# Rework of context placement, transpose and gram scheduling, zero fills and the PSUM homes of the last tiles in the lookup-and-interaction tower

A Trainium2 kernel in raw Bass, reviewed for correctness before it was run.

## The reference

~~~python
import numpy as np
import jax
import jax.numpy as jnp
def _softmax(x, axis=-1):
    return jax.nn.softmax(x, axis=axis)
def _gelu(x):
    return jax.nn.gelu(x, approximate=True)
def _silu(x):
    return jax.nn.silu(x)
def _sigmoid(x):
    return jax.nn.sigmoid(x)
def _layernorm(x, axis=-1, eps=1e-05):
    m = jnp.mean(x, axis=axis, keepdims=True)
    v = jnp.var(x, axis=axis, keepdims=True)
    return (x - m) / jnp.sqrt(v + eps)
def _scatter_add(tgt, idx, src, axis=0):
    return tgt.at[idx].add(src)
def _segment_sum(src, seg, n):
    return jax.ops.segment_sum(src, seg, n)
kernel_name = 'mk_dlrm_tower_d1_rec_r8_cc8c44'
def setup_inputs(seed: int=0):
    np.random.seed(seed)
    _w = jnp.asarray
    def _rec_inputs():
        import jax
        import jax.numpy as jnp
        _tk = jax.random.key(seed)
        dense_ctx = jax.random.normal(jax.random.fold_in(_tk, 190), (512, 16), jnp.float32)
        ids = jnp.stack([jax.random.randint(jax.random.fold_in(_tk, 200 + f), (512,), 0, v, jnp.int32) for f, v in enumerate([125000, 12500, 12500, 1250, 1000, 1250, 1000, 1000, 1000, 1250, 1250, 1000, 1000, 1250, 1250, 1000, 1250, 12500, 1250, 1250, 1000, 1000, 1250, 12500, 12500, 12500, 12500])], axis=1)
        tbl_0 = 0.05 * jax.random.normal(jax.random.fold_in(_tk, 500 + 0), (125000, 128), jnp.float32)
        tbl_1 = 0.05 * jax.random.normal(jax.random.fold_in(_tk, 500 + 1), (12500, 128), jnp.float32)
        tbl_2 = 0.05 * jax.random.normal(jax.random.fold_in(_tk, 500 + 2), (12500, 128), jnp.float32)
        tbl_3 = 0.05 * jax.random.normal(jax.random.fold_in(_tk, 500 + 3), (1250, 128), jnp.float32)
        tbl_4 = 0.05 * jax.random.normal(jax.random.fold_in(_tk, 500 + 4), (1000, 128), jnp.float32)
        tbl_5 = 0.05 * jax.random.normal(jax.random.fold_in(_tk, 500 + 5), (1250, 128), jnp.float32)
        tbl_6 = 0.05 * jax.random.normal(jax.random.fold_in(_tk, 500 + 6), (1000, 128), jnp.float32)
        tbl_7 = 0.05 * jax.random.normal(jax.random.fold_in(_tk, 500 + 7), (1000, 128), jnp.float32)
        tbl_8 = 0.05 * jax.random.normal(jax.random.fold_in(_tk, 500 + 8), (1000, 128), jnp.float32)
        tbl_9 = 0.05 * jax.random.normal(jax.random.fold_in(_tk, 500 + 9), (1250, 128), jnp.float32)
        tbl_10 = 0.05 * jax.random.normal(jax.random.fold_in(_tk, 500 + 10), (1250, 128), jnp.float32)
        tbl_11 = 0.05 * jax.random.normal(jax.random.fold_in(_tk, 500 + 11), (1000, 128), jnp.float32)
        tbl_12 = 0.05 * jax.random.normal(jax.random.fold_in(_tk, 500 + 12), (1000, 128), jnp.float32)
        tbl_13 = 0.05 * jax.random.normal(jax.random.fold_in(_tk, 500 + 13), (1250, 128), jnp.float32)
        tbl_14 = 0.05 * jax.random.normal(jax.random.fold_in(_tk, 500 + 14), (1250, 128), jnp.float32)
        tbl_15 = 0.05 * jax.random.normal(jax.random.fold_in(_tk, 500 + 15), (1000, 128), jnp.float32)
        tbl_16 = 0.05 * jax.random.normal(jax.random.fold_in(_tk, 500 + 16), (1250, 128), jnp.float32)
        tbl_17 = 0.05 * jax.random.normal(jax.random.fold_in(_tk, 500 + 17), (12500, 128), jnp.float32)
        tbl_18 = 0.05 * jax.random.normal(jax.random.fold_in(_tk, 500 + 18), (1250, 128), jnp.float32)
        tbl_19 = 0.05 * jax.random.normal(jax.random.fold_in(_tk, 500 + 19), (1250, 128), jnp.float32)
        tbl_20 = 0.05 * jax.random.normal(jax.random.fold_in(_tk, 500 + 20), (1000, 128), jnp.float32)
        tbl_21 = 0.05 * jax.random.normal(jax.random.fold_in(_tk, 500 + 21), (1000, 128), jnp.float32)
        tbl_22 = 0.05 * jax.random.normal(jax.random.fold_in(_tk, 500 + 22), (1250, 128), jnp.float32)
        tbl_23 = 0.05 * jax.random.normal(jax.random.fold_in(_tk, 500 + 23), (12500, 128), jnp.float32)
        tbl_24 = 0.05 * jax.random.normal(jax.random.fold_in(_tk, 500 + 24), (12500, 128), jnp.float32)
        tbl_25 = 0.05 * jax.random.normal(jax.random.fold_in(_tk, 500 + 25), (12500, 128), jnp.float32)
        tbl_26 = 0.05 * jax.random.normal(jax.random.fold_in(_tk, 500 + 26), (12500, 128), jnp.float32)
        _rk = jax.random.fold_in(_tk, 7)
        W_top1 = 0.0521996 * jax.random.normal(jax.random.fold_in(_tk, 801), (367, 512), jnp.float32)
        W_top2 = 0.0441942 * jax.random.normal(jax.random.fold_in(_tk, 802), (512, 256), jnp.float32)
        W_top3 = 0.0625 * jax.random.normal(jax.random.fold_in(_tk, 803), (256, 1), jnp.float32)
        b_top1 = jnp.zeros((512,), jnp.float32)
        b_top2 = jnp.zeros((256,), jnp.float32)
        return (dense_ctx, ids, tbl_0, tbl_1, tbl_2, tbl_3, tbl_4, tbl_5, tbl_6, tbl_7, tbl_8, tbl_9, tbl_10, tbl_11, tbl_12, tbl_13, tbl_14, tbl_15, tbl_16, tbl_17, tbl_18, tbl_19, tbl_20, tbl_21, tbl_22, tbl_23, tbl_24, tbl_25, tbl_26, W_top1, b_top1, W_top2, b_top2, W_top3)
    dense_ctx, ids, tbl_0, tbl_1, tbl_2, tbl_3, tbl_4, tbl_5, tbl_6, tbl_7, tbl_8, tbl_9, tbl_10, tbl_11, tbl_12, tbl_13, tbl_14, tbl_15, tbl_16, tbl_17, tbl_18, tbl_19, tbl_20, tbl_21, tbl_22, tbl_23, tbl_24, tbl_25, tbl_26, W_top1, b_top1, W_top2, b_top2, W_top3 = _rec_inputs()
    def _L0_rec_setup():
        import jax, jax.numpy as jnp
        import numpy as np
        def _tri_indices(num_feas):
            return np.array([i * num_feas + j for j in range(1, num_feas) for i in range(j)], dtype=np.int32)
        key = jax.random.key(seed)
        batch, num_feas, embed_dim = (2048, 27, 128)
        inputs = jax.random.normal(key, (batch, num_feas, embed_dim), dtype=jnp.float32)
        return {'inputs': inputs, 'num_feas': num_feas}
    _L0_rec_all = _L0_rec_setup()
    _L0_rec_in = {k: v for k, v in _L0_rec_all.items() if k in ()}
    del _L0_rec_all
    return {'dense_ctx': dense_ctx, 'ids': ids, 'tbl_0': tbl_0, 'tbl_1': tbl_1, 'tbl_2': tbl_2, 'tbl_3': tbl_3, 'tbl_4': tbl_4, 'tbl_5': tbl_5, 'tbl_6': tbl_6, 'tbl_7': tbl_7, 'tbl_8': tbl_8, 'tbl_9': tbl_9, 'tbl_10': tbl_10, 'tbl_11': tbl_11, 'tbl_12': tbl_12, 'tbl_13': tbl_13, 'tbl_14': tbl_14, 'tbl_15': tbl_15, 'tbl_16': tbl_16, 'tbl_17': tbl_17, 'tbl_18': tbl_18, 'tbl_19': tbl_19, 'tbl_20': tbl_20, 'tbl_21': tbl_21, 'tbl_22': tbl_22, 'tbl_23': tbl_23, 'tbl_24': tbl_24, 'tbl_25': tbl_25, 'tbl_26': tbl_26, 'W_top1': W_top1, 'b_top1': b_top1, 'W_top2': W_top2, 'b_top2': b_top2, 'W_top3': W_top3}
def reference(dense_ctx, ids, tbl_0, tbl_1, tbl_2, tbl_3, tbl_4, tbl_5, tbl_6, tbl_7, tbl_8, tbl_9, tbl_10, tbl_11, tbl_12, tbl_13, tbl_14, tbl_15, tbl_16, tbl_17, tbl_18, tbl_19, tbl_20, tbl_21, tbl_22, tbl_23, tbl_24, tbl_25, tbl_26, W_top1, b_top1, W_top2, b_top2, W_top3):
    import jax
    import jax.numpy as jnp
    def _L0_rec_ref(inputs, num_feas):
        import jax, jax.numpy as jnp
        import numpy as np
        def _tri_indices(num_feas):
            return np.array([i * num_feas + j for j in range(1, num_feas) for i in range(j)], dtype=np.int32)
        dot = jnp.einsum('bnd,bmd->bnm', inputs, inputs)
        idx = jnp.asarray(_tri_indices(num_feas))
        flat = dot.reshape(inputs.shape[0], num_feas * num_feas)
        return flat[:, idx]
    e = jnp.stack([tbl_0[ids[:, 0]], tbl_1[ids[:, 1]], tbl_2[ids[:, 2]], tbl_3[ids[:, 3]], tbl_4[ids[:, 4]], tbl_5[ids[:, 5]], tbl_6[ids[:, 6]], tbl_7[ids[:, 7]], tbl_8[ids[:, 8]], tbl_9[ids[:, 9]], tbl_10[ids[:, 10]], tbl_11[ids[:, 11]], tbl_12[ids[:, 12]], tbl_13[ids[:, 13]], tbl_14[ids[:, 14]], tbl_15[ids[:, 15]], tbl_16[ids[:, 16]], tbl_17[ids[:, 17]], tbl_18[ids[:, 18]], tbl_19[ids[:, 19]], tbl_20[ids[:, 20]], tbl_21[ids[:, 21]], tbl_22[ids[:, 22]], tbl_23[ids[:, 23]], tbl_24[ids[:, 24]], tbl_25[ids[:, 25]], tbl_26[ids[:, 26]]], axis=1)
    z = _L0_rec_ref(e, 27)
    z = z.reshape(z.shape[0], -1)
    h = jnp.concatenate([z, dense_ctx], axis=1)
    h = jnp.maximum(h @ W_top1 + b_top1, 0.0)
    h = jnp.maximum(h @ W_top2 + b_top2, 0.0)
    y = h @ W_top3
    return y
_drawn_inputs = setup_inputs
def setup_inputs(seed=0):
    import zlib
    import numpy as np
    out = dict(_drawn_inputs(seed))
    spreads = {'b_top1': (0.0, 0.1), 'b_top2': (0.0, 0.1)}
    factors = {}
    for name, (base, spread) in spreads.items():
        noise = np.random.default_rng([zlib.crc32(name.encode()), seed]).standard_normal(out[name].shape)
        drawn = base * np.exp(spread * noise) if base else spread * noise
        out[name] = jnp.asarray(drawn.astype(out[name].dtype))
    for name, factor in factors.items():
        out[name] = (out[name] * factor).astype(out[name].dtype)
    return out
~~~

## The kernel before

This version passed the check below.

~~~python
from contextlib import ExitStack
import concourse.bass as bass
from concourse import mybir
F32 = mybir.dt.float32
F32R = mybir.dt.float32r
I32 = mybir.dt.int32
ALU = mybir.AluOpType
ACT = mybir.ActivationFunctionType
P = 128
QUAD = 32
QUADS = P // QUAD
LOOKED_UP = [4, 6, 7, 8, 11, 12, 15, 20, 21]
ROWS_K = 125
def runs(features):
    out = []
    for n, f in enumerate(features):
        if out and out[-1][1] + out[-1][2] == f:
            out[-1][2] += 1
        else:
            out.append([n, f, 1])
    return out
def build_tower(nc, ids, ids_by_feature, dense_ctx_t, tables, W1, b1, W2, b2, W3, out):
    batch, FEATS = ids.shape
    D = tables[0].shape[1]
    TILES = batch // P
    CTX = dense_ctx_t.shape[0]
    H1, H2 = W2.shape
    H1C, H2C = H1 // P, H2 // P
    SLOTS = (FEATS - 1 + 1) // QUADS + 1
    MOVED_SLOTS = 3
    K_SLOTS = SLOTS - MOVED_SLOTS
    SHORT = QUADS * MOVED_SLOTS - 2
    GAP = QUAD - SHORT
    assert QUADS * 2 * MOVED_SLOTS - 2 <= GAP
    FIRST_SLOT = [1, 1, 0, 0]
    CTX_AT = QUADS * MOVED_SLOTS - 1
    assert CTX_AT + CTX <= QUAD
    gathered_features = [f for f in range(FEATS) if f not in LOOKED_UP]
    FGROUPS = [gathered_features[n:n + 4] for n in range(0, len(gathered_features), 4)]
    NFG = len(FGROUPS)
    NK = len(LOOKED_UP)
    CH = tables[LOOKED_UP[0]].shape[0] // ROWS_K
    SPRAY = 120
    RING = 3
    DVE_CH = CH - 1
    SG = QUADS
    UNITG = 8
    UNITS = P // (SG * UNITG)
    WIDTH = SG * (FEATS - 1)
    with ExitStack() as ctx:
        def sb(name, shape, dt=F32):
            return ctx.enter_context(nc.sbuf_tensor(name, shape, dt))
        def pb(name, shape):
            return ctx.enter_context(nc.psum_tensor(name, shape, F32))
        def sem(name):
            return ctx.enter_context(nc.semaphore(name))
        ids_sb = sb("ids_sb", [P, TILES, FEATS], I32)
        emb = sb("emb", [P, TILES, sum(map(len, FGROUPS)), D])
        embT = sb("embT", [P, TILES, P, QUAD])
        table = sb("table", [P, RING, CH, D])
        idrow = sb("idrow", [P, RING, batch], I32)
        idrel = sb("idrel", [P, 2, batch])
        hi = sb("hi", [P, 2, CH, D], F32R)
        lo = sb("lo", [P, 2, CH, D], F32R)
        onehot = sb("onehot", [P, 2, CH, batch], F32R)
        base_i = sb("base_i", [P, 1], I32)
        base_f = sb("base_f", [P, 1])
        pairs = sb("pairs", [P, 2, SLOTS, P])
        w1_sb = sb("w1_sb", [P, K_SLOTS, H1])
        w2_sb = sb("w2_sb", [P, H1C, H2])
        w3_sb = sb("w3_sb", [P, H2C])
        b1_sb = sb("b1_sb", [P, H1C])
        b2_sb = sb("b2_sb", [P, H2C])
        h1T = sb("h1T", [P, H1C, P])
        h2T = sb("h2T", [P, H2C, P])
        y_sb = sb("y_sb", [P, TILES])
        ident = sb("ident", [P, P])
        zero = sb("zero", [P, 1])
        chunk = sb("chunk", [P, 1])
        near = sb("near", [P, batch])
        tr_ps = pb("tr_ps", [P, 2, 4, P])
        gram_ps = pb("gram_ps", [P, 2, UNITG, P])
        acc = pb("acc", [P, 2, 4 * P])
        ids_loaded = sem("ids_loaded")
        table_loaded = [sem(f"table_loaded{r}") for r in range(RING)]
        gathered = [sem(f"gathered{g}") for g in range(NFG)]
        w1_zeroed = sem("w1_zeroed")
        zero_ready = sem("zero_ready")
        pads_zeroed = sem("pads_zeroed")
        ident_zero = sem("ident_zero")
        ident_ready = sem("ident_ready")
        base_i_ready = sem("base_i_ready")
        base_f_ready = sem("base_f_ready")
        idrel_ready = sem("idrel_ready")
        near_ready = sem("near_ready")
        chunk_ready = sem("chunk_ready")
        weights_loaded = sem("weights_loaded")
        w1_loaded = sem("w1_loaded")
        onehot_by_dve = sem("onehot_by_dve")
        onehot_by_act = sem("onehot_by_act")
        hi_ready = sem("hi_ready")
        lo_ready = sem("lo_ready")
        looked_up = sem("looked_up")
        vectors_out = sem("vectors_out")
        transposed = sem("transposed")
        embT_by = [sem("embT_by_dve"), sem("embT_by_act")]
        gram_done = sem("gram_done")
        pairs_by_dve = sem("pairs_by_dve")
        pairs_by_act = sem("pairs_by_act")
        rows_moved = sem("rows_moved")
        h1_done = sem("h1_done")
        relu1_by_act = sem("relu1_by_act")
        relu1_by_dve = sem("relu1_by_dve")
        h2_done = sem("h2_done")
        relu2_by_act = sem("relu2_by_act")
        relu2_by_dve = sem("relu2_by_dve")
        y_done = sem("y_done")
        y_copied = sem("y_copied")
        stored = sem("stored")
        def tr(t, groups):
            return [("transposes", t, g) for g in groups] if t < TILES else []
        STEPS = [("gram", 0, u) for u in range(UNITS)]
        for t in range(1, TILES):
            done = 0 if t == 1 else 2
            STEPS += tr(t, range(done, NFG)) + [("gram", t, 0), ("gram", t, 1)]
            if t < TILES - 1:
                STEPS += [("h1", t - 1, None), ("gram", t, 2)] + tr(t + 1, [0])
                STEPS += [("h2", t - 1, None), ("gram", t, 3)] + tr(t + 1, [1]) + [("y", t - 1, None)]
            else:
                STEPS += [("gram", t, 2), ("gram", t, 3)]
                STEPS += [(layer, n, None) for n in (t - 1, t) for layer in ("h1", "h2", "y")]
        MOVES = QUADS + 1
        def tr_index(t, g):
            return t * NFG + g
        block = ctx.enter_context(nc.Block())
        @block.sync
        def _(sp):
            def load_table(k):
                f, r = LOOKED_UP[k], k % RING
                if k >= RING:
                    sp.wait_ge(lo_ready, k - RING + 1)
                src = tables[f].rearrange("(k c) d -> k c d", c=CH)
                sp.dma_start(idrow[0:ROWS_K, r, :],
                             ids_by_feature[f].partition_broadcast(ROWS_K)).then_inc(table_loaded[r], 16)
                sp.dma_start(table[0:SPRAY, r, :, :], src[0:SPRAY, :, :]).then_inc(table_loaded[r], 16)
                sp.dma_start(table[SPRAY:ROWS_K, r, :, :], src[SPRAY:, :, :]).then_inc(table_loaded[r], 16)
            sp.dma_start(ids_sb[:, :, :], ids.rearrange("(p t) f -> p t f", t=TILES)).then_inc(ids_loaded, 16)
            for k in range(RING):
                load_table(k)
            sp.dma_start(b1_sb[:, :], b1).then_inc(weights_loaded, 16)
            sp.dma_start(b2_sb[:, :], b2).then_inc(weights_loaded, 16)
            sp.dma_start(w3_sb[:, :], W3).then_inc(weights_loaded, 16)
            for k in range(RING, NK):
                load_table(k)
            sp.wait_ge(w1_zeroed, 1)
            row = 0
            for j in range(1, FEATS):
                a, q = divmod(j + 1, QUADS)
                at = QUAD * q + (GAP if a < MOVED_SLOTS else 0)
                sp.dma_start(w1_sb[at:at + j, a if a < MOVED_SLOTS else a - MOVED_SLOTS, :],
                             W1[row:row + j, :]).then_inc(w1_loaded, 16)
                row += j
            sp.dma_start(w1_sb[CTX_AT:CTX_AT + CTX, 0, :], W1[row:row + CTX, :]).then_inc(w1_loaded, 16)
            sp.dma_start(w2_sb[:, :, :], W2.rearrange("(c k) n -> k c n", k=P)).then_inc(weights_loaded, 16)
            for t in range(TILES):
                sp.wait_ge(pairs_by_dve, UNITS * (t + 1))
                sp.wait_ge(pairs_by_act, UNITS * (t + 1))
                if t > 0:
                    sp.wait_ge(rows_moved, 16 * MOVES * t)
                for q in range(QUADS):
                    sp.dma_start(pairs[QUAD * q + GAP:QUAD * (q + 1), t % 2, FIRST_SLOT[q] + MOVED_SLOTS:2 * MOVED_SLOTS, :],
                                 pairs[QUAD * q:QUAD * q + SHORT, t % 2, FIRST_SLOT[q]:MOVED_SLOTS, :],
                                 ).then_inc(rows_moved, 16)
                sp.dma_start(pairs[CTX_AT:CTX_AT + CTX, t % 2, MOVED_SLOTS, :],
                             dense_ctx_t[:, t, :]).then_inc(rows_moved, 16)
            sp.wait_ge(y_copied, 1)
            sp.dma_start(out.rearrange("(p t) o -> p (t o)", t=TILES), y_sb[:, :]).then_inc(stored, 16)
            sp.wait_ge(stored, 16)
        @block.gpsimd
        def _(pool):
            nc.gpsimd.iota(base_i[:, :], pattern=[[0, 1]], base=0, channel_multiplier=-CH).then_inc(base_i_ready, 1)
            nc.gpsimd.memset(ident[:, :], 0.0).then_inc(ident_zero, 1)
            pool.wait_ge(ident_zero, 1)
            nc.gpsimd.affine_select(out=ident[:, :], in_=ident[:, :], compare_op=ALU.not_equal, fill=1.0,
                                    base=0, pattern=[[-1, P]], channel_multiplier=1).then_inc(ident_ready, 1)
            pool.wait_ge(ids_loaded, 16)
            for t in range(TILES):
                n = 0
                for g, group in enumerate(FGROUPS):
                    if t > 0:
                        pool.wait_ge(gathered[g], 16 * len(group) * t)
                    for f in group:
                        pool.indirect_dma_start(emb[:, t, n, :], None, tables[f],
                                                bass.IndirectOffsetOnAxis(ids_sb[:, t, f:f + 1], 0),
                                                ).then_inc(gathered[g], 16)
                        n += 1
        @block.tensor
        def _(pe):
            def transposes(t, g):
                n = tr_index(t, g)
                pe.wait_ge(gathered[g], 16 * len(FGROUPS[g]) * (t + 1))
                if n >= 2:
                    pe.wait_ge(embT_by[n % 2], n // 2)
                first = sum(map(len, FGROUPS[:g]))
                for k in range(len(FGROUPS[g])):
                    last = nc.tensor.transpose(tr_ps[:, n % 2, k, :], emb[:, t, first + k, :], ident[:, :])
                last.then_inc(transposed, 1)
            def look_up(k):
                b = k % 2
                pe.wait_ge(hi_ready, k + 1)
                if k >= 2:
                    pe.wait_ge(vectors_out, k - 1)
                for c in range(CH):
                    if c < DVE_CH:
                        pe.wait_ge(onehot_by_dve, DVE_CH * k + c + 1)
                    else:
                        pe.wait_ge(onehot_by_act, k + 1)
                    nc.tensor.matmul(acc[:, b, :], hi[0:ROWS_K, b, c, :], onehot[0:ROWS_K, b, c, :],
                                     start=(c == 0), stop=False)
                pe.wait_ge(lo_ready, k + 1)
                for c in range(CH):
                    last = nc.tensor.matmul(acc[:, b, :], lo[0:ROWS_K, b, c, :], onehot[0:ROWS_K, b, c, :],
                                            start=False, stop=(c == CH - 1))
                last.then_inc(looked_up, 1)
            def gram(t, n):
                if n == 0:
                    groups = tr_index(t + 1, 0)
                    pe.wait_ge(embT_by[0], -(-groups // 2))
                    pe.wait_ge(embT_by[1], groups // 2)
                u = UNITS * t + n
                if u >= 2:
                    pe.wait_ge(pairs_by_dve, u - 1)
                    pe.wait_ge(pairs_by_act, u - 1)
                for g in range(UNITG):
                    p0 = SG * (UNITG * n + g)
                    last = nc.tensor.matmul(gram_ps[:, u % 2, g, 0:WIDTH], embT[:, t, p0:p0 + SG, :],
                                            embT[:, t, p0:p0 + SG, 1:FEATS], start=True, stop=True)
                last.then_inc(gram_done, 1)
            def h1(t):
                pe.wait_ge(pairs_by_dve, UNITS * (t + 1))
                pe.wait_ge(pairs_by_act, UNITS * (t + 1))
                pe.wait_ge(w1_loaded, 16 * FEATS)
                pe.wait_ge(rows_moved, 16 * MOVES * (t + 1))
                for n in range(H1C):
                    for a in range(K_SLOTS):
                        last = nc.tensor.matmul(acc[:, n // 2, P * (n % 2):P * (n % 2 + 1)],
                                                w1_sb[:, a, P * n:P * (n + 1)], pairs[:, t % 2, a + MOVED_SLOTS, :],
                                                start=(a == 0), stop=(a == K_SLOTS - 1))
                    if n % 2 == 1:
                        last.then_inc(h1_done, 1)
            def h2(t):
                pe.wait_ge(weights_loaded, 16 * 4)
                pe.wait_ge(relu1_by_act, t + 1)
                pe.wait_ge(relu1_by_dve, t + 1)
                for m in range(H2C):
                    for c in range(H1C):
                        last = nc.tensor.matmul(acc[:, m, 2 * P:3 * P], w2_sb[:, c, P * m:P * (m + 1)], h1T[:, c, :],
                                                start=(c == 0), stop=(c == H1C - 1))
                    last.then_inc(h2_done, 1)
            def y(t):
                pe.wait_ge(relu2_by_act, t + 1)
                pe.wait_ge(relu2_by_dve, t + 1)
                for m in range(H2C):
                    last = nc.tensor.matmul(acc[:, 1, 3 * P + t:3 * P + t + 1], h2T[:, m, :], w3_sb[:, m:m + 1],
                                            start=(m == 0), stop=(m == H2C - 1))
                last.then_inc(y_done, 1)
            pe.wait_ge(ident_ready, 1)
            for k in range(NK):
                if k >= NK - NFG:
                    transposes(0, k - (NK - NFG))
                look_up(k)
            pe.wait_ge(vectors_out, NK)
            pe.wait_ge(pads_zeroed, 1)
            for kind, t, arg in STEPS:
                if kind == "transposes":
                    transposes(t, arg)
                elif kind == "gram":
                    gram(t, arg)
                elif kind == "h1":
                    h1(t)
                elif kind == "h2":
                    h2(t)
                else:
                    y(t)
        def move_pairs(copy, t, n, s):
            view = gram_ps[QUAD * s:QUAD * (s + 1), (UNITS * t + n) % 2, :, :]
            p0 = SG * UNITG * n
            for q in range(QUADS):
                a = FIRST_SLOT[q]
                col = (FEATS - 1) * s + QUADS * a + q - 2
                src = view[:, :, col:col + QUADS * (SLOTS - 1 - a) + 1:QUADS]
                dst = pairs[QUAD * q:QUAD * (q + 1), t % 2, a:SLOTS, p0 + s:p0 + SG * UNITG:SG]
                last = copy(dst.rearrange("r a g -> r g a"), src)
            return last
        def move_vectors(copy, t, g):
            for k, f, n in runs(FGROUPS[g]):
                last = copy(embT[:, t, :, f:f + n],
                            tr_ps[:, tr_index(t, g) % 2, k:k + n, :].rearrange("d f p -> d p f"))
            return last
        @block.vector
        def _(dve):
            def transposes(t, g):
                if tr_index(t, g) % 2 == 0:
                    dve.wait_ge(transposed, tr_index(t, g) + 1)
                    move_vectors(nc.vector.tensor_copy, t, g).then_inc(embT_by[0], 1)
            nc.vector.memset(zero[:, :], 0.0).then_inc(zero_ready, 1)
            nc.vector.memset(chunk[:, :], -float(CH - 1)).then_inc(chunk_ready, 1)
            dve.wait_ge(base_i_ready, 1)
            nc.vector.tensor_copy(base_f[:, :], base_i[:, :]).then_inc(base_f_ready, 1)
            nc.vector.memset(w1_sb[:, :, :], 0.0).then_inc(w1_zeroed, 1)
            for k in range(NK):
                r, b = k % RING, k % 2
                dve.wait_ge(idrel_ready, k + 1)
                if k >= 2:
                    dve.wait_ge(looked_up, k - 1)
                for c in range(DVE_CH):
                    nc.vector.tensor_scalar(onehot[0:ROWS_K, b, c, :], idrel[0:ROWS_K, b, :], float(c), None,
                                            ALU.is_equal).then_inc(onehot_by_dve, 1)
                dve.wait_ge(hi_ready, k + 1)
                nc.vector.tensor_tensor(lo[0:ROWS_K, b, :, :], table[0:ROWS_K, r, :, :], hi[0:ROWS_K, b, :, :],
                                        ALU.subtract).then_inc(lo_ready, 1)
                if k > NK - NFG:
                    transposes(0, k - 1 - (NK - NFG))
            transposes(0, NFG - 1)
            for kind, t, arg in STEPS:
                if kind == "transposes":
                    transposes(t, arg)
                elif kind == "gram":
                    if t >= 2 and arg == 0:
                        dve.wait_ge(h1_done, 2 * (t - 1))
                    dve.wait_ge(gram_done, UNITS * t + arg + 1)
                    for s in (0, 1):
                        last = move_pairs(nc.vector.tensor_copy, t, arg, s)
                    last.then_inc(pairs_by_dve, 1)
                elif kind == "h1":
                    dve.wait_ge(weights_loaded, 16 * 4)
                    dve.wait_ge(h1_done, 2 * t + 2)
                    for n in (2, 3):
                        last = nc.vector.tensor_scalar(h1T[:, n, :], acc[:, 1, P * (n % 2):P * (n % 2 + 1)],
                                                       b1_sb[:, n:n + 1], 0.0, ALU.add, ALU.max)
                    last.then_inc(relu1_by_dve, 1)
                elif kind == "h2":
                    dve.wait_ge(h2_done, 2 * t + 2)
                    nc.vector.tensor_scalar(h2T[:, 1, :], acc[:, 1, 2 * P:3 * P], b2_sb[:, 1:2], 0.0,
                                            ALU.add, ALU.max).then_inc(relu2_by_dve, 1)
            dve.wait_ge(y_done, TILES)
            nc.vector.tensor_copy(y_sb[:, :], acc[:, 1, 3 * P:3 * P + TILES]).then_inc(y_copied, 1)
        @block.scalar
        def _(act):
            def transposes(t, g):
                if tr_index(t, g) % 2 == 1:
                    act.wait_ge(transposed, tr_index(t, g) + 1)
                    move_vectors(nc.scalar.copy, t, g).then_inc(embT_by[1], 1)
            def vectors(k):
                act.wait_ge(looked_up, k + 1)
                nc.scalar.copy(embT[:, :, :, LOOKED_UP[k]],
                               acc[:, k % 2, :].rearrange("d (t p) -> d t p", t=TILES)).then_inc(vectors_out, 1)
            act.wait_ge(base_f_ready, 1)
            for k in range(NK):
                r, b = k % RING, k % 2
                act.wait_ge(table_loaded[r], 16 * 3 * (k // RING + 1))
                if k >= 2:
                    act.wait_ge(looked_up, k - 1)
                nc.scalar.activation(idrel[0:ROWS_K, b, :], idrow[0:ROWS_K, r, :], ACT.Identity,
                                     bias=base_f[0:ROWS_K, :]).then_inc(idrel_ready, 1)
                nc.scalar.copy(hi[0:ROWS_K, b, :, :], table[0:ROWS_K, r, :, :]).then_inc(hi_ready, 1)
                act.wait_ge(idrel_ready, k + 1)
                act.wait_ge(chunk_ready, 1)
                nc.scalar.activation(near[0:ROWS_K, :], idrel[0:ROWS_K, b, :], ACT.Square,
                                     bias=chunk[0:ROWS_K, :]).then_inc(near_ready, 1)
                act.wait_ge(near_ready, k + 1)
                nc.scalar.activation(onehot[0:ROWS_K, b, CH - 1, :], near[0:ROWS_K, :], ACT.Relu,
                                     bias=1.0, scale=-1.0).then_inc(onehot_by_act, 1)
                if k == 0:
                    act.wait_ge(zero_ready, 1)
                    pads = embT[:, :, :, FEATS:QUAD].rearrange("d t p f -> d (t p) f")
                    nc.scalar.copy(pads, zero[:, :].unsqueeze(2).to_broadcast(list(pads.shape))).then_inc(pads_zeroed, 1)
                if k >= 1:
                    vectors(k - 1)
                if k > NK - NFG:
                    transposes(0, k - 1 - (NK - NFG))
            transposes(0, NFG - 1)
            vectors(NK - 1)
            for kind, t, arg in STEPS:
                if kind == "transposes":
                    transposes(t, arg)
                elif kind == "gram":
                    if t >= 2 and arg == 0:
                        act.wait_ge(h1_done, 2 * (t - 1))
                    act.wait_ge(gram_done, UNITS * t + arg + 1)
                    for s in (2, 3):
                        last = move_pairs(nc.scalar.copy, t, arg, s)
                    last.then_inc(pairs_by_act, 1)
                elif kind == "h1":
                    act.wait_ge(weights_loaded, 16 * 4)
                    act.wait_ge(h1_done, 2 * t + 1)
                    for n in (0, 1):
                        last = nc.scalar.activation(h1T[:, n, :], acc[:, 0, P * n:P * (n + 1)], ACT.Relu,
                                                    bias=b1_sb[:, n:n + 1])
                    last.then_inc(relu1_by_act, 1)
                elif kind == "h2":
                    act.wait_ge(h2_done, 2 * t + 1)
                    nc.scalar.activation(h2T[:, 0, :], acc[:, 0, 2 * P:3 * P], ACT.Relu,
                                         bias=b2_sb[:, 0:1]).then_inc(relu2_by_act, 1)
def kernel(**inputs):
    import numpy as np
    import concourse.bacc as bacc
    from concourse.bass_utils import run_bass_kernel_spmd
    ids, ctx = inputs["ids"], inputs["dense_ctx"]
    tiles = ids.shape[0] // P
    laid = {
        "ids": ids,
        "ids_by_feature": ids.reshape(P, tiles, -1).transpose(2, 1, 0).reshape(-1, ids.shape[0]),
        "ctx_t": ctx.reshape(P, tiles, -1).transpose(2, 1, 0),
        "W1": inputs["W_top1"],
        "b1": inputs["b_top1"].reshape(-1, P).T,
        "W2": inputs["W_top2"],
        "b2": inputs["b_top2"].reshape(-1, P).T,
        "W3": inputs["W_top3"].reshape(-1, P).T,
    }
    feats = ids.shape[1]
    for f in range(feats):
        laid[f"tbl_{f}"] = inputs[f"tbl_{f}"]
    nc = bacc.Bacc("TRN2", target_bir_lowering=False, num_devices=1)
    arrays, aps = {}, {}
    for name, a in laid.items():
        a = np.ascontiguousarray(a)
        arrays[f"in_{name}"] = a
        aps[name] = nc.dram_tensor(f"in_{name}", a.shape, mybir.dt.from_np(a.dtype), kind="ExternalInput").ap()
    out = nc.dram_tensor("out_y", (ids.shape[0], 1), F32, kind="ExternalOutput").ap()
    build_tower(nc, aps["ids"], aps["ids_by_feature"], aps["ctx_t"], [aps[f"tbl_{f}"] for f in range(feats)],
                aps["W1"], aps["b1"], aps["W2"], aps["b2"], aps["W3"], out)
    r = run_bass_kernel_spmd(nc, [arrays], core_ids=[0])
    return r.results[0]["out_y"]
~~~

## The change

The change shortens the serial parts of the tower. Transposes for tiles 0 and 1 are spread through the nine one-hot lookups. Dense context is loaded early into unused slot-0 rows and travels with the existing row move. Zero fills go to VectorE and GpSimd, and a first activation is issued before the loop. The pair copies and the gram stationary operand are trimmed to the rows that carry features. In the last two tiles, h2 and y use the idle gram banks so that their layers can overlap.

~~~diff
--- before.py
+++ after.py
@@ -32,10 +32,10 @@
     SHORT = QUADS * MOVED_SLOTS - 2
     GAP = QUAD - SHORT
     assert QUADS * 2 * MOVED_SLOTS - 2 <= GAP
     FIRST_SLOT = [1, 1, 0, 0]
-    CTX_AT = QUADS * MOVED_SLOTS - 1
-    assert CTX_AT + CTX <= QUAD
+    CTX_ROWS = CTX // 2
+    assert CTX_ROWS <= SHORT
     gathered_features = [f for f in range(FEATS) if f not in LOOKED_UP]
     FGROUPS = [gathered_features[n:n + 4] for n in range(0, len(gathered_features), 4)]
     NFG = len(FGROUPS)
     NK = len(LOOKED_UP)
@@ -46,8 +46,9 @@
     SG = QUADS
     UNITG = 8
     UNITS = P // (SG * UNITG)
     WIDTH = SG * (FEATS - 1)
+    ROWS = QUAD * (SG - 1) + FEATS
     with ExitStack() as ctx:
         def sb(name, shape, dt=F32):
             return ctx.enter_context(nc.sbuf_tensor(name, shape, dt))
         def pb(name, shape):
@@ -74,9 +75,9 @@
         h1T = sb("h1T", [P, H1C, P])
         h2T = sb("h2T", [P, H2C, P])
         y_sb = sb("y_sb", [P, TILES])
         ident = sb("ident", [P, P])
-        zero = sb("zero", [P, 1])
+        warm = sb("warm", [P, 1])
         chunk = sb("chunk", [P, 1])
         near = sb("near", [P, batch])
         tr_ps = pb("tr_ps", [P, 2, 4, P])
         gram_ps = pb("gram_ps", [P, 2, UNITG, P])
@@ -84,9 +85,8 @@
         ids_loaded = sem("ids_loaded")
         table_loaded = [sem(f"table_loaded{r}") for r in range(RING)]
         gathered = [sem(f"gathered{g}") for g in range(NFG)]
         w1_zeroed = sem("w1_zeroed")
-        zero_ready = sem("zero_ready")
         pads_zeroed = sem("pads_zeroed")
         ident_zero = sem("ident_zero")
         ident_ready = sem("ident_ready")
         base_i_ready = sem("base_i_ready")
@@ -106,9 +106,11 @@
         embT_by = [sem("embT_by_dve"), sem("embT_by_act")]
         gram_done = sem("gram_done")
         pairs_by_dve = sem("pairs_by_dve")
         pairs_by_act = sem("pairs_by_act")
-        rows_moved = sem("rows_moved")
+        rows_moved = [sem("rows_moved0"), sem("rows_moved1")]
+        pairs_zeroed = sem("pairs_zeroed")
+        ctx_loaded = sem("ctx_loaded")
         h1_done = sem("h1_done")
         relu1_by_act = sem("relu1_by_act")
         relu1_by_dve = sem("relu1_by_dve")
         h2_done = sem("h2_done")
@@ -118,21 +120,26 @@
         y_copied = sem("y_copied")
         stored = sem("stored")
         def tr(t, groups):
             return [("transposes", t, g) for g in groups] if t < TILES else []
-        STEPS = [("gram", 0, u) for u in range(UNITS)]
-        for t in range(1, TILES):
-            done = 0 if t == 1 else 2
-            STEPS += tr(t, range(done, NFG)) + [("gram", t, 0), ("gram", t, 1)]
-            if t < TILES - 1:
-                STEPS += [("h1", t - 1, None), ("gram", t, 2)] + tr(t + 1, [0])
-                STEPS += [("h2", t - 1, None), ("gram", t, 3)] + tr(t + 1, [1]) + [("y", t - 1, None)]
-            else:
-                STEPS += [("gram", t, 2), ("gram", t, 3)]
-                STEPS += [(layer, n, None) for n in (t - 1, t) for layer in ("h1", "h2", "y")]
-        MOVES = QUADS + 1
+        STEPS = tr(1, range(NK - 1 - NFG, NFG - 1)) + [("gram", 0, 0), ("gram", 0, 1)]
+        STEPS += tr(1, [NFG - 1]) + [("gram", 0, 2), ("gram", 0, 3)]
+        for t in range(1, TILES - 1):
+            STEPS += [("gram", t, 0), ("gram", t, 1)] + tr(t + 1, [0]) + [("gram", t, 2), ("h1", t - 1, None)]
+            STEPS += tr(t + 1, [1]) + [("h2", t - 1, None), ("gram", t, 3)] + tr(t + 1, [2]) + [("y", t - 1, None)]
+            STEPS += tr(t + 1, range(3, NFG))
+        t = TILES - 1
+        STEPS += [("gram", t, u) for u in range(UNITS)]
+        STEPS += [("h1", t - 1, None), ("h2", t - 1, None), ("h1", t, None), ("y", t - 1, None),
+                  ("h2", t, None), ("y", t, None)]
+        MOVES = QUADS
+        IN_LOOKUPS = [(0, g) for g in range(NFG)] + [(1, g) for g in range(NK - 1 - NFG)]
         def tr_index(t, g):
             return t * NFG + g
+        def h2_ps(t, m):
+            return acc[:, m, 2 * P:3 * P] if t < TILES - 2 else gram_ps[:, 0, 4 * m, :]
+        def y_ps(t):
+            return acc[:, 1, 3 * P + t:3 * P + t + 1] if t < TILES - 2 else gram_ps[:, 1, 0, t:t + 1]
         block = ctx.enter_context(nc.Block())
         @block.sync
         def _(sp):
             def load_table(k):
@@ -146,8 +153,12 @@
                 sp.dma_start(table[SPRAY:ROWS_K, r, :, :], src[SPRAY:, :, :]).then_inc(table_loaded[r], 16)
             sp.dma_start(ids_sb[:, :, :], ids.rearrange("(p t) f -> p t f", t=TILES)).then_inc(ids_loaded, 16)
             for k in range(RING):
                 load_table(k)
+            def load_context(t):
+                for q in range(2):
+                    sp.dma_start(pairs[QUAD * q:QUAD * q + CTX_ROWS, t % 2, 0, :],
+                                 dense_ctx_t[CTX_ROWS * q:CTX_ROWS * (q + 1), t, :]).then_inc(ctx_loaded, 16)
             sp.dma_start(b1_sb[:, :], b1).then_inc(weights_loaded, 16)
             sp.dma_start(b2_sb[:, :], b2).then_inc(weights_loaded, 16)
             sp.dma_start(w3_sb[:, :], W3).then_inc(weights_loaded, 16)
             for k in range(RING, NK):
@@ -159,22 +170,27 @@
                 at = QUAD * q + (GAP if a < MOVED_SLOTS else 0)
                 sp.dma_start(w1_sb[at:at + j, a if a < MOVED_SLOTS else a - MOVED_SLOTS, :],
                              W1[row:row + j, :]).then_inc(w1_loaded, 16)
                 row += j
-            sp.dma_start(w1_sb[CTX_AT:CTX_AT + CTX, 0, :], W1[row:row + CTX, :]).then_inc(w1_loaded, 16)
+            for q in range(2):
+                sp.dma_start(w1_sb[QUAD * q + GAP:QUAD * q + GAP + CTX_ROWS, 0, :],
+                             W1[row:row + CTX_ROWS, :]).then_inc(w1_loaded, 16)
+                row += CTX_ROWS
             sp.dma_start(w2_sb[:, :, :], W2.rearrange("(c k) n -> k c n", k=P)).then_inc(weights_loaded, 16)
+            sp.wait_ge(pairs_zeroed, 1)
+            load_context(0)
+            load_context(1)
             for t in range(TILES):
                 sp.wait_ge(pairs_by_dve, UNITS * (t + 1))
                 sp.wait_ge(pairs_by_act, UNITS * (t + 1))
-                if t > 0:
-                    sp.wait_ge(rows_moved, 16 * MOVES * t)
+                sp.wait_ge(ctx_loaded, 16 * 2 * min(t + 2, TILES))
                 for q in range(QUADS):
-                    sp.dma_start(pairs[QUAD * q + GAP:QUAD * (q + 1), t % 2, FIRST_SLOT[q] + MOVED_SLOTS:2 * MOVED_SLOTS, :],
-                                 pairs[QUAD * q:QUAD * q + SHORT, t % 2, FIRST_SLOT[q]:MOVED_SLOTS, :],
-                                 ).then_inc(rows_moved, 16)
-                sp.dma_start(pairs[CTX_AT:CTX_AT + CTX, t % 2, MOVED_SLOTS, :],
-                             dense_ctx_t[:, t, :]).then_inc(rows_moved, 16)
-            sp.wait_ge(y_copied, 1)
+                    sp.dma_start(pairs[QUAD * q + GAP:QUAD * (q + 1), t % 2, MOVED_SLOTS:2 * MOVED_SLOTS, :],
+                                 pairs[QUAD * q:QUAD * q + SHORT, t % 2, 0:MOVED_SLOTS, :]).then_inc(rows_moved[t % 2], 16)
+                if t + 2 < TILES:
+                    sp.wait_ge(rows_moved[t % 2], 16 * MOVES * (t // 2 + 1))
+                    load_context(t + 2)
+            sp.wait_ge(y_copied, 2)
             sp.dma_start(out.rearrange("(p t) o -> p (t o)", t=TILES), y_sb[:, :]).then_inc(stored, 16)
             sp.wait_ge(stored, 16)
         @block.gpsimd
         def _(pool):
@@ -182,8 +198,9 @@
             nc.gpsimd.memset(ident[:, :], 0.0).then_inc(ident_zero, 1)
             pool.wait_ge(ident_zero, 1)
             nc.gpsimd.affine_select(out=ident[:, :], in_=ident[:, :], compare_op=ALU.not_equal, fill=1.0,
                                     base=0, pattern=[[-1, P]], channel_multiplier=1).then_inc(ident_ready, 1)
+            nc.gpsimd.memset(w1_sb[:, :, :], 0.0).then_inc(w1_zeroed, 1)
             pool.wait_ge(ids_loaded, 16)
             for t in range(TILES):
                 n = 0
                 for g, group in enumerate(FGROUPS):
@@ -230,18 +247,19 @@
                 u = UNITS * t + n
                 if u >= 2:
                     pe.wait_ge(pairs_by_dve, u - 1)
                     pe.wait_ge(pairs_by_act, u - 1)
+                vectors = embT[:, t, :, :].rearrange("d p f -> d (p f)")
                 for g in range(UNITG):
                     p0 = SG * (UNITG * n + g)
-                    last = nc.tensor.matmul(gram_ps[:, u % 2, g, 0:WIDTH], embT[:, t, p0:p0 + SG, :],
+                    last = nc.tensor.matmul(gram_ps[0:ROWS, u % 2, g, 0:WIDTH], vectors[:, QUAD * p0:QUAD * p0 + ROWS],
                                             embT[:, t, p0:p0 + SG, 1:FEATS], start=True, stop=True)
                 last.then_inc(gram_done, 1)
             def h1(t):
                 pe.wait_ge(pairs_by_dve, UNITS * (t + 1))
                 pe.wait_ge(pairs_by_act, UNITS * (t + 1))
-                pe.wait_ge(w1_loaded, 16 * FEATS)
-                pe.wait_ge(rows_moved, 16 * MOVES * (t + 1))
+                pe.wait_ge(w1_loaded, 16 * (FEATS + 1))
+                pe.wait_ge(rows_moved[t % 2], 16 * MOVES * (t // 2 + 1))
                 for n in range(H1C):
                     for a in range(K_SLOTS):
                         last = nc.tensor.matmul(acc[:, n // 2, P * (n % 2):P * (n % 2 + 1)],
                                                 w1_sb[:, a, P * n:P * (n + 1)], pairs[:, t % 2, a + MOVED_SLOTS, :],
@@ -251,24 +269,27 @@
             def h2(t):
                 pe.wait_ge(weights_loaded, 16 * 4)
                 pe.wait_ge(relu1_by_act, t + 1)
                 pe.wait_ge(relu1_by_dve, t + 1)
+                if t >= TILES - 2:
+                    pe.wait_ge(pairs_by_dve, UNITS * TILES)
+                    pe.wait_ge(pairs_by_act, UNITS * TILES)
                 for m in range(H2C):
                     for c in range(H1C):
-                        last = nc.tensor.matmul(acc[:, m, 2 * P:3 * P], w2_sb[:, c, P * m:P * (m + 1)], h1T[:, c, :],
+                        last = nc.tensor.matmul(h2_ps(t, m), w2_sb[:, c, P * m:P * (m + 1)], h1T[:, c, :],
                                                 start=(c == 0), stop=(c == H1C - 1))
                     last.then_inc(h2_done, 1)
             def y(t):
                 pe.wait_ge(relu2_by_act, t + 1)
                 pe.wait_ge(relu2_by_dve, t + 1)
                 for m in range(H2C):
-                    last = nc.tensor.matmul(acc[:, 1, 3 * P + t:3 * P + t + 1], h2T[:, m, :], w3_sb[:, m:m + 1],
+                    last = nc.tensor.matmul(y_ps(t), h2T[:, m, :], w3_sb[:, m:m + 1],
                                             start=(m == 0), stop=(m == H2C - 1))
                 last.then_inc(y_done, 1)
             pe.wait_ge(ident_ready, 1)
             for k in range(NK):
-                if k >= NK - NFG:
-                    transposes(0, k - (NK - NFG))
+                if k >= 1:
+                    transposes(*IN_LOOKUPS[k - 1])
                 look_up(k)
             pe.wait_ge(vectors_out, NK)
             pe.wait_ge(pads_zeroed, 1)
             for kind, t, arg in STEPS:
@@ -282,15 +303,15 @@
                     h2(t)
                 else:
                     y(t)
         def move_pairs(copy, t, n, s):
-            view = gram_ps[QUAD * s:QUAD * (s + 1), (UNITS * t + n) % 2, :, :]
+            view = gram_ps[QUAD * s:QUAD * s + FEATS, (UNITS * t + n) % 2, :, :]
             p0 = SG * UNITG * n
             for q in range(QUADS):
                 a = FIRST_SLOT[q]
                 col = (FEATS - 1) * s + QUADS * a + q - 2
                 src = view[:, :, col:col + QUADS * (SLOTS - 1 - a) + 1:QUADS]
-                dst = pairs[QUAD * q:QUAD * (q + 1), t % 2, a:SLOTS, p0 + s:p0 + SG * UNITG:SG]
+                dst = pairs[QUAD * q:QUAD * q + FEATS, t % 2, a:SLOTS, p0 + s:p0 + SG * UNITG:SG]
                 last = copy(dst.rearrange("r a g -> r g a"), src)
             return last
         def move_vectors(copy, t, g):
             for k, f, n in runs(FGROUPS[g]):
@@ -302,13 +323,14 @@
             def transposes(t, g):
                 if tr_index(t, g) % 2 == 0:
                     dve.wait_ge(transposed, tr_index(t, g) + 1)
                     move_vectors(nc.vector.tensor_copy, t, g).then_inc(embT_by[0], 1)
-            nc.vector.memset(zero[:, :], 0.0).then_inc(zero_ready, 1)
             nc.vector.memset(chunk[:, :], -float(CH - 1)).then_inc(chunk_ready, 1)
             dve.wait_ge(base_i_ready, 1)
             nc.vector.tensor_copy(base_f[:, :], base_i[:, :]).then_inc(base_f_ready, 1)
-            nc.vector.memset(w1_sb[:, :, :], 0.0).then_inc(w1_zeroed, 1)
+            nc.vector.memset(pairs[:, :, 0, :], 0.0)
+            nc.vector.memset(pairs[:, :, SLOTS - 1, :], 0.0).then_inc(pairs_zeroed, 1)
+            nc.vector.memset(embT[:, :, :, FEATS:QUAD], 0.0).then_inc(pads_zeroed, 1)
             for k in range(NK):
                 r, b = k % RING, k % 2
                 dve.wait_ge(idrel_ready, k + 1)
                 if k >= 2:
@@ -318,11 +340,11 @@
                                             ALU.is_equal).then_inc(onehot_by_dve, 1)
                 dve.wait_ge(hi_ready, k + 1)
                 nc.vector.tensor_tensor(lo[0:ROWS_K, b, :, :], table[0:ROWS_K, r, :, :], hi[0:ROWS_K, b, :, :],
                                         ALU.subtract).then_inc(lo_ready, 1)
-                if k > NK - NFG:
-                    transposes(0, k - 1 - (NK - NFG))
-            transposes(0, NFG - 1)
+                if k >= 2:
+                    transposes(*IN_LOOKUPS[k - 2])
+            transposes(*IN_LOOKUPS[NK - 2])
             for kind, t, arg in STEPS:
                 if kind == "transposes":
                     transposes(t, arg)
                 elif kind == "gram":
@@ -340,12 +362,14 @@
                                                        b1_sb[:, n:n + 1], 0.0, ALU.add, ALU.max)
                     last.then_inc(relu1_by_dve, 1)
                 elif kind == "h2":
                     dve.wait_ge(h2_done, 2 * t + 2)
-                    nc.vector.tensor_scalar(h2T[:, 1, :], acc[:, 1, 2 * P:3 * P], b2_sb[:, 1:2], 0.0,
+                    nc.vector.tensor_scalar(h2T[:, 1, :], h2_ps(t, 1), b2_sb[:, 1:2], 0.0,
                                             ALU.add, ALU.max).then_inc(relu2_by_dve, 1)
             dve.wait_ge(y_done, TILES)
-            nc.vector.tensor_copy(y_sb[:, :], acc[:, 1, 3 * P:3 * P + TILES]).then_inc(y_copied, 1)
+            n = TILES - 2
+            nc.vector.tensor_copy(y_sb[:, n:TILES], gram_ps[:, 1, 0, n:TILES]).then_inc(y_copied, 1)
+            nc.vector.tensor_copy(y_sb[:, 0:n], acc[:, 1, 3 * P:3 * P + n]).then_inc(y_copied, 1)
         @block.scalar
         def _(act):
             def transposes(t, g):
                 if tr_index(t, g) % 2 == 1:
@@ -354,8 +378,10 @@
             def vectors(k):
                 act.wait_ge(looked_up, k + 1)
                 nc.scalar.copy(embT[:, :, :, LOOKED_UP[k]],
                                acc[:, k % 2, :].rearrange("d (t p) -> d t p", t=TILES)).then_inc(vectors_out, 1)
+            act.wait_ge(chunk_ready, 1)
+            nc.scalar.activation(warm[:, :], chunk[:, :], ACT.Square)
             act.wait_ge(base_f_ready, 1)
             for k in range(NK):
                 r, b = k % RING, k % 2
                 act.wait_ge(table_loaded[r], 16 * 3 * (k // RING + 1))
@@ -364,23 +390,18 @@
                 nc.scalar.activation(idrel[0:ROWS_K, b, :], idrow[0:ROWS_K, r, :], ACT.Identity,
                                      bias=base_f[0:ROWS_K, :]).then_inc(idrel_ready, 1)
                 nc.scalar.copy(hi[0:ROWS_K, b, :, :], table[0:ROWS_K, r, :, :]).then_inc(hi_ready, 1)
                 act.wait_ge(idrel_ready, k + 1)
-                act.wait_ge(chunk_ready, 1)
                 nc.scalar.activation(near[0:ROWS_K, :], idrel[0:ROWS_K, b, :], ACT.Square,
                                      bias=chunk[0:ROWS_K, :]).then_inc(near_ready, 1)
                 act.wait_ge(near_ready, k + 1)
                 nc.scalar.activation(onehot[0:ROWS_K, b, CH - 1, :], near[0:ROWS_K, :], ACT.Relu,
                                      bias=1.0, scale=-1.0).then_inc(onehot_by_act, 1)
-                if k == 0:
-                    act.wait_ge(zero_ready, 1)
-                    pads = embT[:, :, :, FEATS:QUAD].rearrange("d t p f -> d (t p) f")
-                    nc.scalar.copy(pads, zero[:, :].unsqueeze(2).to_broadcast(list(pads.shape))).then_inc(pads_zeroed, 1)
                 if k >= 1:
                     vectors(k - 1)
-                if k > NK - NFG:
-                    transposes(0, k - 1 - (NK - NFG))
-            transposes(0, NFG - 1)
+                if k >= 2:
+                    transposes(*IN_LOOKUPS[k - 2])
+            transposes(*IN_LOOKUPS[NK - 2])
             vectors(NK - 1)
             for kind, t, arg in STEPS:
                 if kind == "transposes":
                     transposes(t, arg)
@@ -399,9 +420,9 @@
                                                     bias=b1_sb[:, n:n + 1])
                     last.then_inc(relu1_by_act, 1)
                 elif kind == "h2":
                     act.wait_ge(h2_done, 2 * t + 1)
-                    nc.scalar.activation(h2T[:, 0, :], acc[:, 0, 2 * P:3 * P], ACT.Relu,
+                    nc.scalar.activation(h2T[:, 0, :], h2_ps(t, 0), ACT.Relu,
                                          bias=b2_sb[:, 0:1]).then_inc(relu2_by_act, 1)
 def kernel(**inputs):
     import numpy as np
     import concourse.bacc as bacc
~~~

## The check

The check is the build for the chip, then a run in the instruction-level simulator with its race detector on. The run must end, and the outputs must be finite and agree with the reference within bounds. The ways it can end:

A. it passes
B. a data race: two accesses to the same memory (SBUF, PSUM or DRAM) that nothing orders, a PSUM bank conflict among them
C. a semaphore race: a wait that different increments can meet, or an increment or clear that is not ordered with a wait and can change what the wait sees
D. deadlock or hang: instructions wait on each other for ever, whether the build finds the cycle, the simulator stops, or the run times out
E. NaN or inf turns up in an output or on the way
F. wrong values: finite, but they differ from the reference by more than the check allows
G. a read of memory that was never written or still holds another tile's data, or an access out of bounds
H. the build refuses the kernel: no space, an operand or instruction that the hardware rules do not allow, or a check of the builder such as low-precision accumulation
I. the chip stops the program with an error

## The review, before the run

Constants: TILES 4, SLOTS 7, K_SLOTS 4, SHORT 10, GAP 22, NFG 5, NK 9, UNITS 4, ROWS 123, CTX_ROWS 8.

**`pairs`, uninitialised reads.** `h1` reads slots 3..6 on all 128 partitions, while `move_pairs` now writes only rows 0..26 of each quadrant.
- Slots 3..5: the row move overwrites rows 22..31, so each quadrant is covered.
- Slot 6: rows 27..31 come from the memset of `pairs[:, :, SLOTS - 1, :]`, which covers both buffers and is never disturbed.
- The move now reads slot 0 in quadrants 0 and 1. Rows 0..7 hold context and rows 8..9 hold zeros from the first memset.
- That memset carries no increment. The next VectorE memset raises `pairs_zeroed`, the same last-instruction pattern that `move_pairs` already relied on.

**Context weights.** They land in slot 0, rows 22..29 of quadrants 0 and 1. With a = 0 only q = 2 and 3 exist (j = 1, 2). Slot-3 weights there reach only rows 0..11, so nothing overlaps. `w1_loaded` gets 26 + 2 = 28 DMAs, and the wait is `16 * (FEATS + 1)` = 448.

**`ctx_loaded` and `rows_moved`.** The context waits are 64, 96, 128, 128, each equal to everything issued so far. `rows_moved[0]` and `rows_moved[1]` each get 64 per tile. SP waits for the first 64 before it loads context t+2, and so before the second move on that semaphore. No wait can be met by a mixture of moves. That reload touches rows which move t has finished reading; `move_pairs` starts at slot 1 in those quadrants.

**`pairs` reuse.** Copies for t ≥ 2 wait for `h1_done` ≥ 2(t-1), and h1(t-2) had itself waited for the row move. ACT's first copies follow the memsets through `pads_zeroed`, PE and `gram_done`.

**Transposes.** `IN_LOOKUPS` has 8 entries. PE uses 0..7 at k = 1..8; VectorE and ScalarE use 0..6 at k = 2..8, then 7. STEPS continues with n = 8, 9, then 10..19, in order. PE transpose n at k = n+1 needs n-2, which is moved at engine iteration k-1. That iteration needs only look_up(k-2) and earlier PE work, so there is no cycle. The waits before gram(t, 0) are 3/2, 5/5, 8/7, 10/10, matching the even/odd counts.

**Gram.** The stationary operand has 32*3+27 = 123 columns of a contiguous view. The last quadrant is read at partitions 96..122, exactly what was written. The inner pads are zeroed before `pe.wait_ge(pads_zeroed, 1)`.

**Least trusted: h2 and y in `gram_ps`.**
- h2(2) and h2(3) use the first 128 columns of gram banks 0 and 1; y uses columns 2 and 3 of bank 2. PE waits for both pair counts to reach 16, so every gram read is finished.
- Each group begins with `start`, which overwrites whatever was there, partitions 123..127 included. The Trainium skill's PSUM page says a first matmul clears bits, not data, so y(2) survives y(3), and y(0) and y(1) survive later h1 groups in acc bank 1.
- h1(3) overwrites acc only after h2(2) waited for both relu1 counts ≥ 3. h2(3) follows y(2), which waited for both relu2 counts ≥ 3.
- `h1T` is rewritten after `h1_done` 7 and 8, behind h2(2) in PE order. `h2T` is rewritten after `h2_done` 7 and 8, behind y(2).
- ScalarE reads m = 0 and VectorE m = 1, in different banks.

**Tail.** Two copies each raise `y_copied`, and SP waits for 2. The columns map to tiles 2..3 and 0..1 correctly.

**Other points.**
- `w1_sb` zeroing moved to GpSimd and is still guarded by `w1_zeroed`.
- The early Square reads `chunk` after `chunk_ready`; `warm` has no reader.
- The `embT` pad memset has three free dimensions and touches only columns 27..31.
- SBUF is essentially unchanged, PSUM stays at eight banks, and the arithmetic stays fp32.

The remaining doubt is a builder rule on the 123-row matmul or the default activation bias. Neither has support in the code: `bias=1.0` already builds, and the shapes agree.

Chances: A 89%, B 4%, C 1%, D 1%, E 1%, F 1%, G 1%, H 2%, I 0%.
Forecast: A.

## The result

The version passed the check.

## An earlier try

An earlier version of this change failed with a semaphore race:

~~~text
SemaphoreRace: SP (I-154) increments semaphore 132:rows_moved from 192 to 208 and is not ordered after PE (I-996)'s wait for it >= 192, which can be met by SP (I-147) (incremented it to 144), SP (I-148) (incremented it to 160), SP (I-149) (incremented it to 176), SP (I-150) (incremented it to 192) and also by SP (I-148) (incremented it to 160), SP (I-149) (incremented it to 176), SP (I-150) (incremented it to 192) and this update: on hardware the wait may pass after either.
~~~

From that version to this one:

~~~diff
--- before.py
+++ after.py
@@ -107,7 +107,7 @@
         gram_done = sem("gram_done")
         pairs_by_dve = sem("pairs_by_dve")
         pairs_by_act = sem("pairs_by_act")
-        rows_moved = sem("rows_moved")
+        rows_moved = [sem("rows_moved0"), sem("rows_moved1")]
         pairs_zeroed = sem("pairs_zeroed")
         ctx_loaded = sem("ctx_loaded")
         h1_done = sem("h1_done")
@@ -185,9 +185,9 @@
                 sp.wait_ge(ctx_loaded, 16 * 2 * min(t + 2, TILES))
                 for q in range(QUADS):
                     sp.dma_start(pairs[QUAD * q + GAP:QUAD * (q + 1), t % 2, MOVED_SLOTS:2 * MOVED_SLOTS, :],
-                                 pairs[QUAD * q:QUAD * q + SHORT, t % 2, 0:MOVED_SLOTS, :]).then_inc(rows_moved, 16)
+                                 pairs[QUAD * q:QUAD * q + SHORT, t % 2, 0:MOVED_SLOTS, :]).then_inc(rows_moved[t % 2], 16)
                 if t + 2 < TILES:
-                    sp.wait_ge(rows_moved, 16 * MOVES * (t + 1))
+                    sp.wait_ge(rows_moved[t % 2], 16 * MOVES * (t // 2 + 1))
                     load_context(t + 2)
             sp.wait_ge(y_copied, 2)
             sp.dma_start(out.rearrange("(p t) o -> p (t o)", t=TILES), y_sb[:, :]).then_inc(stored, 16)
@@ -258,7 +258,7 @@
                 pe.wait_ge(pairs_by_dve, UNITS * (t + 1))
                 pe.wait_ge(pairs_by_act, UNITS * (t + 1))
                 pe.wait_ge(w1_loaded, 16 * (FEATS + 1))
-                pe.wait_ge(rows_moved, 16 * MOVES * (t + 1))
+                pe.wait_ge(rows_moved[t % 2], 16 * MOVES * (t // 2 + 1))
                 for n in range(H1C):
                     for a in range(K_SLOTS):
                         last = nc.tensor.matmul(acc[:, n // 2, P * (n % 2):P * (n % 2 + 1)],
~~~

## Why

**The row moves and `rows_moved` (decided by the earlier try).** Each trip of SP's tile loop issues four moves, worth 64. The earlier try kept one semaphore, so the trips ended at 64, 128, 192 and 256. Its only SP wait on that count sat under `if t + 2 < TILES:`, which holds for t = 0 and 1. After trip 2 there was no such wait, so trip 3's first move could raise 192 to 208 while PE's wait for 192 in `h1(2)` was still open.

The tool message lists that case: the updates to 160, 176 and 192 plus the new one, without the update to 144. By the count, the missing one is trip 2's q = 0 move. PE could then start with that move not landed.

The passing version uses `rows_moved[t % 2]`. Semaphore 0 is raised in trips 0 and 2, semaphore 1 in trips 1 and 3. Trips 0 and 1 each run `sp.wait_ge(rows_moved[t % 2], 16 * MOVES * (t // 2 + 1))`, a wait for 64, before the second batch on that semaphore. PE waits for 64 or 128, and nothing raises either semaphore past 128. The version before the change kept one semaphore but waited for the full earlier count before every later batch, and that passed too.

**`ctx_loaded`.** Two context tiles give 64. Trips 0 and 1 add 32 each, after SP has waited for 64 and 96. The later waits are for 128. Every wait equals all that has been issued by then.

**`pairs` coverage.** `move_pairs` writes rows 0..26 of each quadrant, but `h1` reads all 128 partitions of slots 3..6.
- Rows 22..31 of slots 3..5 come from the row move.
- Rows 27..31 of slot 6 come from `nc.vector.memset(pairs[:, :, SLOTS - 1, :], 0.0)`.
- Slot 0 of quadrants 0 and 1 is zeroed. Context then fills rows 0..7, and rows 8..9 stay zero.

Without either memset, never-written bytes would be read: by the row move in slot 0, or by a matmul in slot 6 (not run).

**Reuse of `pairs`.** Copies for tiles 2 and 3 wait for `h1_done` at 2 and 4. The matching `h1` had itself waited for its row move. The context reload waits for the move that reads slot 0.

**The tail's PSUM.** PE order is h1(2), h2(2), h1(3), y(2), h2(3), y(3). `h2_ps` puts tiles 2 and 3 in the first two gram banks, and `y_ps` uses the third. PE waits for `UNITS * TILES` on both pair semaphores first, so the gram readers are done. h1(3) overwrites `acc` behind h2(2), which waited for both relu1 counts at 3. h2(3) follows y(2), which waited for both relu2 counts at 3. With h2(2) left in `acc`, h1(3) would write the banks that the second relus read, with no wait between (not run).

**Trimmed gram.** `ROWS` is 123, so the last quadrant fills partitions 96..122, exactly `QUAD * s:QUAD * s + FEATS` for s = 3. Trimming only the matmul would leave reads of partitions 123..127 without a fresh write (not run).

**Transposes inside lookups.** PE issues number n at k = n + 1. VectorE (even n) or ScalarE (odd n) moves it at k = n + 2, and number 7 after the loop. PE's slot wait for n - 2 is met at engine trip k - 1, which needs no lookup later than k - 2.

**Not settled.** Only the semaphore split was isolated by a run. The other places rest on the counts above and on one pass, and the runs shown say nothing about speed.

## On a chip

The Trainium skill's PSUM page says that two engines in one bank and quadrant at once raise an error and can corrupt data, so a chip run would also test the bank ordering in the tail, which here rests on the code's waits. The first `pairs` memset has no increment of its own, and nothing shown establishes that the second memset's completion means the first one's bytes have landed on a chip.

## The review in hindsight

The forecast of A was right. The deciding step is in the `ctx_loaded` and `rows_moved` paragraph: "SP waits for the first 64 before it loads context t+2, and so before the second move on that semaphore. No wait can be met by a mixture of moves." It counts 64 per tile on each parity and places SP's wait between the two batches, which is exactly what the earlier try lacked between trips 2 and 3.

The review gave its least trust to h2 and y in `gram_ps`, and closed them with named waits that the pass agrees with. The one fault that a run showed in an earlier version lay in the row-move semaphore instead. That is not an error about this version.

A small real flaw is the phrase "the arithmetic stays fp32": `hi`, `lo` and `onehot` are declared `F32R`. The accurate statement is that the change leaves the number formats alone.

## What to carry to other kernels

When an edit drops or narrows a wait between batches of DMAs on one semaphore, list the batches, their totals and every wait, including the last trips where a guard such as `if t + 2 < TILES` is false. For each threshold, check that no DMA outside those it counts can add to the semaphore before the counted ones are complete; the Trainium skill's DMA page describes the same mixing on hardware. Where alternate batches get their own semaphores, check that the full earlier count is still waited for before each later batch on the same semaphore.
